# A change to a kernel

A Trainium2 kernel in raw Bass. Each change is traced through the code before it is run; then its result is given, and at the end why.

## The inputs

From the reference program:

~~~python
kernel_name = 'mk_metaformer_d2_conv_nchw96_r2_6967a9'
~~~

The reference program's inputs, by name, type and shape:

~~~text
x: float32 [4, 48, 64, 64]
L0_conv_in_w: float32 [96, 48]
L0_conv_in_b: float32 [96]
L0_conv_dw_w: float32 [96, 1, 3, 3]
L0_conv_dw_b: float32 [96]
L0_conv_x_proj_weight: float32 [4, 5, 96]
L0_conv_dt_projs_weight: float32 [4, 96, 3]
L0_conv_dt_projs_bias: float32 [4, 96]
L0_conv_A_logs: float32 [384, 1]
L0_conv_Ds: float32 [384]
L0_conv_ln_w: float32 [96]
L0_conv_ln_b: float32 [96]
L0_conv_out_w: float32 [48, 96]
L0_conv_out_b: float32 [48]
L0_ffn_W1: float32 [192, 48]
L0_ffn_b1: float32 [192]
L0_ffn_W2: float32 [48, 192]
L0_ffn_b2: float32 [48]
L1_conv_in_proj_w: float32 [192, 48]
L1_conv_conv2d_w: float32 [96, 1, 3, 3]
L1_conv_m_in_proj_w: float32 [192, 96]
L1_conv_m_conv1d_w: float32 [96, 1, 3]
L1_conv_m_conv1d_b: float32 [96]
L1_conv_m_x_proj_w: float32 [38, 96]
L1_conv_m_dt_proj_w: float32 [96, 6]
L1_conv_m_dt_proj_b: float32 [96]
L1_conv_m_A_log: float32 [96, 16]
L1_conv_m_D: float32 [96]
L1_conv_m_out_proj_w: float32 [96, 96]
L1_conv_out_proj_w: float32 [48, 96]
L1_ffn_W1: float32 [192, 48]
L1_ffn_b1: float32 [192]
L1_ffn_W2: float32 [48, 192]
L1_ffn_b2: float32 [48]
~~~

## The kernel

This version passes the check below. Parts that the changes do not touch are left out, as marked.

~~~python
from contextlib import ExitStack
import concourse.bass as bass
from concourse import mybir
F32 = mybir.dt.float32
BF16 = mybir.dt.bfloat16
F16 = mybir.dt.float16
F8 = mybir.dt.float8e5
ALU = mybir.AluOpType
ACT = mybir.ActivationFunctionType
B, C, H, W = 4, 48, 64, 64
T = H * W
DI = 96
K4 = 4
R0 = 3
NS = 16
R1 = 6
P = 128
J = DI // 32
ROWS = 8
CH = ROWS * W
NCH = T // CH
TC = 1024
# ... lines 23 to 29 stand in the diff
NCS = T // CS
LEAD = 4
def done(i):
# ... lines 33 to 42 stand in the diff
def clear_past(pool, past):
    for sem in past:
        pool.sem_clear(sem)
def bcast(ap, n):
    return ap.unsqueeze(1).broadcast_to([ap.shape[0], n, ap.shape[1]])
class Mem:
    def __init__(self, nc, scope, sems):
        self.nc, self.scope, self.sems = nc, scope, sems
    def sb(self, name, shape, dtype=F32):
        return self.scope.enter_context(self.nc.sbuf_tensor(name, shape, dtype))
    def ps(self, name, shape, dtype=F32):
        return self.scope.enter_context(self.nc.psum_tensor(name, shape, dtype))
    def sem(self, name):
# ... lines 56 to 61 left out
class Weights:
    def __init__(self, nc, m, D, G, ps, ps_dt, ps_low):
        self.nc, self.D, self.G, self.ps_dt, self.ps_low = nc, D, G, ps_dt, ps_low
# ... lines 65 to 76 left out
        self.dtw = m.sb("dtw", [B * R0 + 1, J * K4 * P])
        self.dt_parts = [m.sb(f"dt_part{i}", [B * R0 + 1, J * K4 * P], BF16) for i in range(3)]
# ... lines 79 to 84 left out
        self.first = [(G["pack_norm"][:], D["pack_norm"])]
# ... lines 86 to 104 left out
    def act_alog(self, act):
        act.wait_ge(self.loaded, 16 * (len(self.loads) + J))
        for n in range(4):
            rows = slice(32 * n, 32 * n + 32)
            self.nc.scalar.activation(self.G["a1"][rows], self.R["l1_alog"][rows, :, n::4], ACT.Exp).then_inc(self.alog_exp, 1)
        self.nc.scalar.activation(self.G["ln1"][:], self.G["eps"][:, 2:3], ACT.Ln).then_inc(self.alog_exp, 1)
    def sp_first(self, sp):
        for dst, src in self.first:
# ... lines 113 to 124 left out
    def sp_scan(self, sp):
        sp.wait_ge(self.stored, 16 * 6)
        wdt, dtw0, loaded = self.G["scan_w"], self.D["dtw0"], self.G["scan_w_loaded"]
        for g, part in enumerate(W_PARTS):
            sp.dma_start(wdt[DTR * g:DTR * g + DTR].rearrange("r j k p -> r (j k p)"), dtw0[part, 0:DTR, :]).then_inc(loaded, 16)
# ... lines 130 to 142 left out
    def pool_shape(self, pool):
        nc, G, R, n = self.nc, self.G, self.R, 0
# ... lines 145 to 155 left out
        for j in range(J):
            rows = slice(32 * j, 32 * j + 32)
# ... lines 158 to 161 left out
            for first, at in ((2, 0), (0, NS)):
                nc.gpsimd.tensor_copy(G["wdt"][rows, DI + at:DI + at + NS].rearrange("p (g i) -> p g i", g=2),
                                      xbc[:, first:first + 2, :]).then_inc(self.shaped, 1)
# ... lines 165 to 170 left out
    def pe_bias(self, pe):
        pe.wait_ge(self.loaded, 16 * (len(self.loads) + J))
        for j in range(J):
            last = self.nc.tensor.matmul(self.ps, self.out0[:, j, 0, :], self.lnb[:, j:j + 1],
                                         start=(j == 0), stop=(j == J - 1))
        last.then_inc(self.bias_mm, 1)
# ... lines 177 to 187 left out
    def dve_make(self, dve):
        nc, G, made, cast = self.nc, self.G, self.made, self.cast
# ... lines 190 to 197 left out
        nc.vector.tensor_tensor(G["out0_bias"][:], self.ps, self.outb[:], ALU.add).then_inc(made, 1)
# ... lines 199 to 210 left out
class Norm:
    def __init__(self, nc, m, G, tag, eps, q, sq, rs):
        self.nc, self.G, self.eps, self.q, self.sq, self.rs = nc, G, eps, q, sq, rs
        self.centred, self.squared, self.var, self.log, self.rstd = (
            m.sem(f"{tag}_{x}") for x in ("centred", "squared", "var", "log", "rstd"))
    def pe_centre(self, src, s):
        for p in range(2):
            last = self.nc.tensor.matmul(self.q[s][:, p, :], self.G["cmat"][:], src[:, p, :], start=True, stop=True)
        last.then_inc(self.centred, 1)
# ... lines 220 to 222 left out
    def pe_var(self, pe, i, s):
        pe.wait_ge(self.squared, i + 1)
        for p in range(2):
            last = self.nc.tensor.matmul(self.q[s][:, 2 + p, :], self.G["omat"][:], self.sq[s][:, p, :],
                                         start=True, stop=True)
        last.then_inc(self.var, 1)
    def act_rstd(self, act, i, s):
        act.wait_ge(self.var, i + 1)
        self.nc.scalar.activation(self.rs[s][:], self.q[s][:, 2:4, :], ACT.Ln,
                                  bias=self.G["eps"][:, self.eps:self.eps + 1]).then_inc(self.log, 1)
        act.wait_ge(self.log, i + 1)
        self.nc.scalar.activation(self.rs[s][:], self.rs[s][:], ACT.Exp, scale=-0.5).then_inc(self.rstd, 1)
# ... lines 235 to 240 left out
FFN_CHAIN = {"centre": 1.1, "square": 0.8, "var": 1.1, "rstd": 1.4, "quantise": 0.8, "hid0": 0.7, "hid16_0": 1.1,
             "hid1": 0.7, "hid16_1": 1.1, "hid8": 2.3, "out": 1.1, "out16": 0.8, "add": 1.3}
class Ffn:
    def __init__(self, nc, m, G, layer, q, sq, rs):
        self.nc, self.G, self.layer, self.q = nc, G, layer, q
# ... lines 246 to 251 left out
        self.x_ready, self.biased, self.hid8, self.out_mm, self.out16, self.outb, self.done = (
            m.sem(f"f{layer}_{x}") for x in ("x_ready", "biased", "hid8", "out_mm", "out16", "outb", "done"))
    def dve_quantise(self, dve, i, s):
        self.norm.dve_scale(dve, i, s, self.x8[s][:]).then_inc(self.x_ready, 1)
    def pe_hidden(self, pe, i, s, p):
# ... lines 257 to 262 left out
        for u in range(4):
            last = self.nc.tensor.matmul(self.q[s][0:DI, u, :], w1[:, u, :], self.x8[s][:, p, :],
                                         start=True, stop=True)
        last.then_inc(self.hid[p], 1)
    def act_hidden(self, act, i, s, p):
        act.wait_ge(self.hid[p], i + 1)
        self.nc.scalar.activation(self.h16[s][:, 4 * p:4 * p + 4, :], self.q[s][0:DI, :, :],
                                  ACT.Identity).then_inc(self.hid16[p], 1)
# ... lines 271 to 278 left out
    def dve_hidden(self, dve, i, s):
# ... lines 280 to 282 left out
        for half in range(2):
            self.nc.vector.tensor_scalar(h[:, :, half, :], h[:, :, half, :], b1[:, half:half + 1], 0.0,
                                         ALU.add, ALU.max).then_inc(self.biased, 1)
# ... lines 286 to 288 left out
    def pe_out(self, pe, i, s):
# ... lines 290 to 292 left out
        for p in range(2):
            for hf in range(2):
                for bl in range(2):
                    rows, u = slice(64 * bl, 64 * bl + 64), 2 * bl + hf
                    last = self.nc.tensor.matmul(self.q[s][rows, p, :], w2[:, u, rows], self.h8[s][:, 4 * p + u, :],
                                                 start=(hf == 0), stop=(hf == 1))
        last.then_inc(self.out_mm, 1)
    def act_out(self, act, i, s):
        act.wait_ge(self.out_mm, i + 1)
        self.nc.scalar.activation(self.o16[s][:], self.q[s][:, 0:2, :], ACT.Identity).then_inc(self.out16, 1)
    def dve_out(self, dve, i, s, x):
        b2 = self.G[f"b2_{self.layer}"]
        dve.wait_ge(self.out16, i + 1)
        self.nc.vector.tensor_scalar(self.o16[s][:], self.o16[s][:], b2[:, 0:1], None, ALU.add).then_inc(self.outb, 1)
        dve.wait_ge(self.outb, i + 1)
        self.nc.vector.tensor_tensor(x, x, self.o16[s][:], ALU.add).then_inc(self.done, 1)
# ... lines 309 to 322 left out
    sp.dma_start(tile, src[:, :, tokens(i, size)].rearrange("b d t -> d b t")).then_inc(sem, 16)
def store_dense(sp, dst, tile, i, sem, size=CH):
    sp.dma_start(dst[:, :, tokens(i, size)].rearrange("b d t -> d b t"), tile[:]).then_inc(sem, 16)
def load_pack(sp, tile, src, i, sem, size=CH):
    sp.dma_start(tile[:], src[:, :, tokens(i, size)].rearrange("j p t -> p j t")).then_inc(sem, 16)
def store_pack(sp, dst, tile, i, sem, size=CH):
    sp.dma_start(dst[:, :, tokens(i, size)].rearrange("j p t -> p j t"), tile[:]).then_inc(sem, 16)
def load_unpacked(sp, tile, src, i, sem, size=CH):
    for j in range(J):
        sp.dma_start(tile[32 * j:32 * j + 32, :, :],
                     src[j, :, tokens(i, size)].rearrange("(b d) t -> d b t", b=B)).then_inc(sem, 16)
def store_unpacked(sp, dst, tile, i, sem, size=CH):
    for j in range(J):
        sp.dma_start(dst[j, :, tokens(i, size)].rearrange("(b d) t -> d b t", b=B),
                     tile[32 * j:32 * j + 32, :, :]).then_inc(sem, 16)
def in_flight(eng, *stages, slots=SLOTS, chunks=NCS):
    def steps(i0, first, exists):
        for c in first:
            for ahead, stage in stages:
                if exists(c + ahead):
                    stage(eng, i0 + c + ahead, (c + ahead) % slots)
    steps(0, range(-slots, 0), lambda i: i >= 0)
    with eng.Fori(0, chunks // slots - 1) as turn:
        steps(slots * turn, range(slots), lambda i: True)
    steps(chunks - slots, range(slots), lambda i: i < slots)
def stages_of(chain, slots=SLOTS, **stages):
    turn = sum(chain.values()) / slots
    start, place = 0, {"load": (slots, 0.5 * turn)}
    for name, length in chain.items():
        place[name] = (slots - 1 - int(start // turn), start % turn)
        start += length
    return [(place[name][0], stage) for name, stage in sorted(stages.items(), key=lambda item: place[item[0]][1])]
def chunk_pairs(eng, step):
    with eng.Fori(0, NCH // 2 - 1) as pair:
        for s in range(2):
            step(2 * pair + s, s, True)
    for s in range(2):
        step(NCH - 2 + s, s, False)
def dma_done(i, s, n, slots=2):
    return (i - s) * (n // slots) + n
def over_pairs(eng, n, back, step):
    def run(i0, parts, first=False, last=False):
        for mth in parts:
            def at(d):
                c, part = divmod(mth + d, n)
                return None if first and c < 0 or last and c >= 2 else (i0 + c, c % 2, part)
            step(at)
    run(0, range(back), first=True)
    with eng.Fori(0, NCH // 2 - 1) as pair:
        run(2 * pair, range(back, 2 * n + back))
    run(NCH - 2, range(back, 2 * n + back), last=True)
def take(*stages):
    def step(at):
        for d, stage in stages:
            if at(-d) is not None:
                stage(*at(-d))
    return step
class Conv:
    def __init__(self, nc, m, tag, pairs, inner, taps, cv, q, q1):
        self.nc, self.pairs, self.inner, self.taps, self.cv, self.q, self.q1 = nc, pairs, inner, taps, cv, q, q1
        self.low, self.acc = ([m.sb(f"{tag}_{n}{r}", [DI, CH]) for r in range(2)] for n in ("low", "acc"))
        self.inner_mm, self.low_out, self.pair_mm, self.tap, self.tapped = (
            m.sem(f"{tag}_{n}") for n in ("inner_mm", "low_out", "pair_mm", "tap", "tapped"))
    def lead_pe(self, pe):
        lead(pe, self.inner_mm, self.pair_mm)
    def lead_dve(self, dve):
        lead(dve, self.tap, self.tapped)
    def inner_of(self, pe, s, b, u):
        rows, at = (slice(0, C + 1), 2 * W) if b % 2 == 0 else (slice(64, CIN), W)
        pe.wait_ge(self.low_out, freed(u))
        self.nc.tensor.matmul(self.q1[b % 2][:], self.inner[rows, :], self.cv[s][rows, b, at:at + CH],
                              start=True, stop=True).then_inc(self.inner_mm, 1)
    def products(self, pe, s, b, u):
# ... lines 396 to 399 left out
        pe.wait_ge(self.tapped, freed(u))
        out = self.q[r][:].rearrange("d (r w) -> d r w", w=W)
        src = self.cv[s][0:CIN, b, 0:CH].rearrange("c (r w) -> c r w", w=W)
        for tap in (1, 0, 2):
            o, i = COLUMNS[tap]
            last = self.nc.tensor.matmul(out[:, :, o], self.pairs[:, tap, :], src[:, :, i], start=(tap == 1), stop=(tap == 2))
        last.then_inc(self.pair_mm, 1)
    def copy_low(self, act, b, u):
        act.wait_ge(self.inner_mm, done(u))
        act.wait_ge(self.tapped, freed(u))
        self.nc.scalar.activation(self.low[b % 2][:], self.q1[b % 2][:], ACT.Identity).then_inc(self.low_out, 1)
    def add_taps(self, dve, b, u):
# ... lines 412 to 415 left out
        for k, tap in enumerate((1, 0, 2)):
# ... lines 417 to 420 left out
            self.nc.vector.scalar_tensor_tensor(acc[:, :, o], low[:, :, i], self.taps[:, tap:tap + 1], before[:, :, o],
                                                ALU.mult, ALU.add).then_inc(self.tap if k < 2 else self.tapped, 1)
COLUMNS = ((slice(1, W), slice(0, W - 1)), (slice(0, W), slice(0, W)), (slice(0, W - 1), slice(1, W)))
# ... lines 424 to 430 left out
def front0_phase(nc, D, G, sems, past):
    with ExitStack() as scope:
# ... lines 433 to 439 left out
        def bank(s, half):
            return qn[s][0:DI, 2 * half:2 * half + 2, :].rearrange("d a t -> d (a t)")
# ... lines 442 to 468 left out
        def _(sp):
# ... lines 470 to 497 left out
            def store_bc(i):
# ... lines 499 to 501 left out
                for name, rows in (("dt0", slice(0, B * K4 * R0)), ("bc0", slice(64, DI))):
# ... lines 503 to 523 left out
            for s in range(2):
                sp.wait_ge(stored[s], (NCH // 2) * nst)
        @block.tensor
        def _(pe):
            conv.lead_pe(pe)
            lead(pe, proj, norm.centred)
            pe.wait_ge(weights.consts, 16 * len(weights.first))
# ... lines 531 to 545 left out
            def project(u):
                i, b = u // B, u % B
                s = i % 2
                if b == 0:
                    pe.wait_ge(left, freed(i))
                pe.wait_ge(act_z, done(u))
                last = nc.tensor.matmul(q[s], G["l0_xproj"][:, b, :], z[s][:, b, :], start=(b == 0), stop=(b == B - 1))
                if b == B - 1:
                    last.then_inc(proj, 1)
# ... lines 555 to 559 left out
            for u in range(UNITS + 2):
# ... lines 561 to 564 left out
                if norm_at(u) is not None:
                    centre(norm_at(u))
                if norm_at(u - 1) is not None:
# ... lines 568 to 572 left out
        def _(act):
            act.preload_act_table_set(LOG_EXP_SET)
            lead(act, conv.low_out, act_z, hi, mid)
            weights.act_load(act)
            act.wait_ge(weights.consts, 16 * len(weights.first))
            def silu(u):
# ... lines 579 to 583 left out
                nc.scalar.activation(z[s][:, b, :], conv.acc[b % 2][:], ACT.Silu, bias=G["l0_dwb"][:, 0:1]).then_inc(act_z, 1)
            def split_hi(i):
# ... lines 586 to 588 left out
                nc.scalar.activation(bc[i % 2][:, 0, :], q[i % 2], ACT.Identity).then_inc(hi, 1)
            def split_mid(i):
                act.wait_ge(left, done(i))
                nc.scalar.activation(bc[i % 2][:, 1, :], rest[i % 2][:], ACT.Identity).then_inc(mid, 1)
# ... lines 593 to 598 left out
            act.preload_act_table_set(SILU_SET)
            act.wait_ge(weights.early_loaded, 16 * len(weights.early))
            for u in range(UNITS + 4):
# ... lines 602 to 609 left out
                if norm_at(u) is not None:
                    norm.act_square(act, norm_at(u), 0)
                if norm_at(u - 1) is not None:
                    act.preload_act_table_set(LOG_EXP_SET)
# ... lines 614 to 616 left out
                    act.preload_act_table_set(SILU_SET)
        @block.vector
        def _(dve):
            conv.lead_dve(dve)
            lead(dve, left, lo)
            def scale(n):
# ... lines 623 to 625 left out
            def taps(u):
                dve.wait_ge(act_z, freed(u))
# ... lines 628 to 636 left out
            for n in range(AHEAD):
                scale(n)
            weights.dve_conv(dve)
            for u in range(UNITS + 4):
                if norm_at(u - 2) is not None:
                    scale(norm_at(u - 2))
                if u < UNITS:
                    taps(u)
                if u >= 3 and (u - 3) % B == B - 1:
                    split_left((u - 3) // B)
                if u >= 4 and (u - 4) % B == B - 1:
                    split_lo((u - 4) // B)
                if u == PREPARE + 1:
                    weights.dve_make(dve)
def scan0_phase(nc, D, G, sems, past):
    with ExitStack() as scope:
        m = Mem(nc, scope, sems)
        z = [m.sb(f"b_z{r}", [P, T]) for r in range(2)]
        yrow, ycol = (m.sb(f"b_{n}", [P, T]) for n in ("yrow", "ycol"))
        dtx = [m.sb(f"b_dt{k}", [BIAS_ROW + 3, T], BF16) for k in range(K4)]
        bcx = m.sb("b_bc", [DI, T], BF16)
# ... lines 658 to 676 stand in the diff
        block = scope.enter_context(nc.Block())
        def seen(tile, col, piece, parts=1, part=0):
            size = T // NTC // parts
            start = piece * (T // NTC) + part * size
            if not col:
                return tile[:, start:start + size]
            return tile.rearrange("p (h w) -> p w h", h=H)[:, start // H:(start + size) // H, :]
        def seen_rows(tile, col, piece, v):
            if not col:
                return seen(tile, col, piece, TC // CH, v)
            start = (piece * TC + v * CH) // H
            return tile.rearrange("p (h w) -> p h w", h=H)[:, :, start:start + CH // H]
        def by_rows(ap, col):
            return ap.rearrange("p (w h) -> p h w", h=H) if col else ap
        def by_column(ap, col):
            return ap.rearrange("p (w h) -> p w h", h=H) if col else ap
        def half(i, v):
            return 2 * i + v + 1 + LEAD
        def in_order(back):
            return ((0, 1), (1, 0)) if back else ((0, 0), (1, 1))
        def adds_done(j, st):
            return (n - NTC) * j + max(0, st + 1 - NTC) + LEAD
        @block.sync
        def _(sp):
            def load_dt(k):
                for g, part in enumerate(X_PARTS):
                    sp.dma_start(dtx[k][DTR * g:DTR * g + DTR, :], D["dt0"][part, DTR * k:DTR * k + DTR, :]).then_inc(dt_loaded[k], 16)
                sp.dma_start(dtx[k][BIAS_ROW:BIAS_ROW + 3, :], D["ones"].broadcast_to([3, T])).then_inc(dt_loaded[k], 16)
            def load_z(j):
                sp.dma_start(z[j % 2][:], D["z0"][j]).then_inc(z_loaded[j % 2], 16)
            def store(j):
                for c in range(NTC):
                    piece = steps[3 * NTC + c][3]
                    sp.wait_ge(added, adds_done(j, 3 * NTC + c))
                    sp.nop(nofuse=True)
                    part = slice(piece * TC, piece * TC + TC)
                    sp.dma_start(D["y0"][j, :, part], yrow[:, part]).then_inc(y_stored, 16)
            sp.sem_inc(y_stored, 16 * NTC)
            load_dt(order[0][0])
            load_z(0)
            sp.dma_start(bcx[:], D["bc0"].rearrange("a r t -> (a r) t")).then_inc(bc_loaded, 16)
            for k, _, _ in order[1:]:
                load_dt(k)
            load_z(1)
            for j in range(J):
                if j + 2 < J:
                    sp.wait_ge(u_ready, j * n + n + LEAD)
                    load_z(j + 2)
                store(j)
            sp.wait_ge(y_stored, 16 * NTC * (J + 1))
            sp.nop(nofuse=True)
# ... lines 728 to 742 stand in the diff
                k, col, back, piece, first = steps[st]
                v = in_order(back)[o][1]
# ... lines 745 to 808 stand in the diff
                dve.wait_ge(b_mm, half(i, o))
                nc.vector.tensor_tensor(u[s][:, part], u[s][:, part], q_b[:], ALU.mult).then_inc(driven, 1)
            def scan(i, s, back, first):
                way = slice(None, None, -1) if back else slice(None)
                dve.wait_ge(driven, half(i, 1))
                dve.wait_ge(da_ready, done(i))
                dve.wait_ge(scanned, done(i - 1))
                dve.wait_ge(read, half(i - 2, 1))
                carried = 0.0 if first else h[1 - s][:, 0:1] if back else h[1 - s][:, TC - 1:TC]
                nc.vector.tensor_tensor_scan(h[s][:, way], q_a[s][:, way], u[s][:, way], carried,
                                             ALU.mult, ALU.add).then_inc(scanned, 1)
            def times_c(j, st, o):
                i, s, piece = j * n + st, st % 2, steps[st][3]
                v = in_order(steps[st][2])[o][1]
                part = slice(v * CH, v * CH + CH)
                dve.wait_ge(scanned, done(i))
                dve.wait_ge(c_mm, half(i, o))
                if st < NTC:
                    dve.wait_ge(merged, NTC * j + LEAD)
                    at = piece * TC + v * CH
                    nc.vector.tensor_tensor(ycol[:, at:at + CH], h[s][:, part], q_c[:], ALU.mult).then_inc(read, 1)
# ... lines 830 to 844 stand in the diff
            dve.wait_ge(a_loaded, 32)
# ... lines 846 to 855 stand in the diff
            clear_past(pool, past)
            def merge(j, m, c):
                rows = slice(c * TC // W, (c + 1) * TC // W)
                part = yrow[:, c * TC:c * TC + TC].rearrange("p (h w) -> p h w", w=W)
                if m == 0:
                    pool.wait_ge(y_begun, NTC * j + NTC)
                    pool.wait_ge(added, adds_done(j, 2 * NTC - 1))
                nc.gpsimd.tensor_tensor(part, part, ycol[:].rearrange("p (w h) -> p h w", w=W)[:, rows, :],
                                        ALU.add).then_inc(merged, 1)
            for i in range(J * n + 2):
                j, st = divmod(i, n)
                if j < J:
                    s = st % 2
# ... lines 869 to 877 stand in the diff
                    s = st % 2
                    k, col, back, piece, first = steps[st]
                    pool.wait_ge(read, half(i - 2, 1))
                    if not col:
                        m, odd = divmod(st - 2 * NTC, 2)
                        if odd == 0:
                            merge(j, m, steps[3 * NTC + m][3])
                        pool.wait_ge(merged, NTC * j + m + 1 + LEAD)
                    y = (yrow, ycol)[col][:, piece * TC:piece * TC + TC]
                    pool.wait_ge(added, adds_done(j, st - 1))
                    nc.gpsimd.tensor_tensor(y, y, g[s][:], ALU.add).then_inc(added, 1)
def load_cv_unit(eng, D, G, v, loaded):
# ... lines 890 to 893 left out
    eng.dma_start(cva[0:C + 1, :], xpad[b, :, row:row + ROWS + 2, :].rearrange("c r w -> c (r w)")).then_inc(loaded, 16)
    eng.dma_start(cva[64:64 + C + 1, 0:CH],
                  xpad[b, :, row + 1:row + 1 + ROWS, :].rearrange("c r w -> c (r w)")).then_inc(loaded, 16)
    eng.dma_start(cvb[0:C + 1, :],
                  xpad[b, :, row + 2:row + 2 + ROWS, :].rearrange("c r w -> c (r w)")).then_inc(loaded, 16)
    eng.dma_start(cvb[64:64 + C + 1, :].rearrange("c (r w) -> c r w", w=W)[:, :, 0:W - 1],
                  xpad[b, :, row + 2:row + 2 + ROWS, 1:W]).then_inc(loaded, 16)
def back0_phase(nc, D, G, sems, past):
    with ExitStack() as scope:
# ... lines 903 to 918 left out
        def _(pool):
            for s in range(SLOTS):
                nc.gpsimd.memset(xin[s][:], 0.0).then_inc(zeroed, 1)
            lead(pool, sum_half, y_summed, sq_half, sq_summed)
# ... lines 923 to 926 left out
            def add_three(src, s, i, half, whole):
                nc.gpsimd.tensor_tensor(ys[s][:], src[s][:, 0, :], src[s][:, 1, :], ALU.add).then_inc(half, 1)
                pool.wait_ge(half, done(i))
                nc.gpsimd.tensor_tensor(ys[s][:], ys[s][:], src[s][:, 2, :], ALU.add).then_inc(whole, 1)
            def y_sum(pool, i, s):
                pool.wait_ge(loaded[s], dma_done(i, s, 48, SLOTS))
                pool.wait_ge(var, freed(i, SLOTS))
# ... lines 934 to 944 left out
        def _(sp):
# ... lines 946 to 948 left out
            def load(sp, i, s):
                sp.wait_ge(x1, freed(i, SLOTS))
# ... lines 951 to 970 left out
        def _(pe):
            lead(pe, mean, var, proj, norm.centred, ffn.norm.centred)
            def y_mean(pe, i, s):
                pe.wait_ge(y_summed, done(i))
                pe.wait_ge(xn_ready, freed(i, SLOTS))
# ... lines 976 to 979 left out
            def project(pe, i, s):
                pe.wait_ge(normed, done(i))
                for j in range(J):
                    for p in range(2):
                        rows = slice(64 * p, 64 * p + 64)
                        last = nc.tensor.matmul(q[s][:, 1 + 2 * p, :], G["out0"][rows, j, p, :], y[s][rows, j, :],
                                                start=(j == 0), stop=(j == J - 1))
                last.then_inc(proj, 1)
# ... lines 988 to 997 left out
        def _(act):
            act.preload_act_table_set(LOG_EXP_SET)
# ... lines 1000 to 1003 left out
            def y_rstd(act, i, s):
                act.wait_ge(var, done(i))
                nc.scalar.activation(yrs[s][:], q[s][:, 1, :], ACT.Ln, bias=G["eps"][:, 0:1]).then_inc(log, 1)
                act.wait_ge(log, done(i))
                nc.scalar.activation(yrs[s][:], yrs[s][:], ACT.Exp, scale=-0.5).then_inc(rstd, 1)
# ... lines 1009 to 1012 left out
        def _(dve):
# ... lines 1014 to 1020 left out
            def add_x(dve, i, s):
                dve.wait_ge(proj, done(i))
                dve.wait_ge(stored[s], dma_done(i, s, 32, SLOTS))
                nc.vector.scalar_tensor_tensor(x[s][:], q[s][:, 1:4:2, :], G["out0_bias"][:, 0:1], xin[s][:], ALU.add,
                                               ALU.add).then_inc(x1, 1)
            def add(dve, i, s):
# ... lines 1027 to 1037 left out
def mid1_phase(nc, D, G, sems, past):
    with ExitStack() as scope:
# ... lines 1040 to 1055 left out
        q_a = m.ps("m_qa", [P, J, CH])
        q_c = m.ps("m_qc", [P, CH])
# ... lines 1058 to 1066 left out
        cv_loaded, gt_stored, dldu_stored, dlb_loaded, bt_loaded, y_stored = (
# ... lines 1068 to 1072 left out
        def exists(v):
            return 0 <= v < UNITS
# ... lines 1075 to 1078 left out
        def steps(k):
            return 0 <= k < 4 * UNITS
        @block.gpsimd
        def _(pool):
# ... lines 1083 to 1090 left out
            def drive(k):
                if not steps(k):
                    return
                u, n = divmod(k, 4)
                if n == 0:
                    pool.wait_ge(bt_loaded[u % 2], 64 * (u // 2 + 1))
                    pool.wait_ge(dlb_loaded[u % 2], 64 * (u // 2 + 1))
                if k >= 3:
                    pool.wait_ge(scanned, 3 * (k - 3) + 3)
                nc.gpsimd.tensor_tensor(ub[k % 3][:], dlb[u % 2][:, J:2 * J, :], bcast(bt[u % 2][:, n, :], J),
                                        ALU.mult).then_inc(ub_ready, 1)
            def conv_sum(v):
# ... lines 1103 to 1107 left out
                nc.gpsimd.tensor_tensor(acc[:], tp[0][:], tp[1][:], ALU.add).then_inc(summed, 1)
                pool.wait_ge(summed, 2 * v + 1)
                nc.gpsimd.tensor_tensor(acc[:], acc[:], tp[2][:], ALU.add).then_inc(summed, 1)
# ... lines 1111 to 1117 left out
            def du_of(v):
                if not exists(v):
                    return
                pool.wait_ge(delta, v + 1)
                nc.gpsimd.tensor_tensor(dldu[v % 2][:, 1, :], dldu[v % 2][:, 0, :], xm[v % 4][0:DI, :],
                                        ALU.mult).then_inc(du_ready, 1)
            def step(t, s, k):
                if s == 0:
                    rounding(t + 2)
                if s == 2:
                    du_of(t + 2)
                drive(k + 2)
                if s == 1:
                    conv_sum(t + 3)
            turns(step)
        @block.sync
        def _(sp):
# ... lines 1135 to 1140 left out
            def store_gate(v):
                if not exists(v):
                    return
                part, b = unit(v)
                sp.wait_ge(gt_ready, v + 1)
                sp.dma_start(D["gate1"][b, :, part], gt[v % 2][:]).then_inc(gt_stored[v % 2], 16)
# ... lines 1147 to 1177 left out
            def store_y(v):
                if not exists(v):
                    return
                part, b = unit(v)
                sp.wait_ge(y_ready, v + 1)
                sp.dma_start(D["y1"][b, :, part], yo[v % 2][:]).then_inc(y_stored[v % 2], 16)
            def step(t, s, k):
                if s == 0:
                    store_rows(t + 2)
                if s == 1:
                    store_y(t - 1)
                    if t + 6 >= 2:
                        load_cv(t + 6)
                if s == 2:
                    store_drive(t + 2)
                    store_gate(t + 4)
                if s == 3:
                    load_rows(t + 2)
                    load_drive(t + 2)
            turns(step)
            for r in range(2):
                sp.wait_ge(gt_stored[r], 16 * (UNITS // 2))
                sp.wait_ge(y_stored[r], 16 * (UNITS // 2))
        @block.tensor
        def _(pe):
# ... lines 1203 to 1226 left out
            def gate_of(v):
# ... lines 1228 to 1231 left out
                if v >= 2:
                    pe.wait_ge(delta, v - 1)
# ... lines 1234 to 1249 left out
            def dt_of(v):
                if not exists(v):
                    return
                pe.wait_ge(xm_ready, v + 1)
                if v == 0:
                    pe.wait_ge(zeroed, NZ)
                pe.wait_ge(gt_ready, min(v + 2, UNITS))
                nc.tensor.matmul(q_g[:], G["wdt"][:], xm[v % 4][:], start=True, stop=True).then_inc(dt_mm, 1)
            def c_of(k):
# ... lines 1259 to 1262 left out
                if k >= 1:
                    pe.wait_ge(read, k)
                nc.tensor.matmul(q_c[:], G["selc"][DI:P, 4 * n:4 * n + 4, :], bcr[u % 4][DI:P, :], start=True, stop=True).then_inc(c_mm, 1)
# ... lines 1266 to 1270 left out
            def add_up(k):
# ... lines 1272 to 1274 left out
                pe.wait_ge(read, k + 1)
                if n == 0 and u >= 1:
                    pe.wait_ge(y_ready, u)
                for j in range(J):
                    last = nc.tensor.matmul(q_y[32 * j:32 * j + 32, :], G["seld"][:], g[k % 2][:, j, :],
                                            start=(n == 0), stop=(n == 3))
                last.then_inc(added, 1)
            def step(t, s, k):
                if s == 0:
                    z_of(t + 3)
                    skip_of(t - 1)
                if s == 1:
                    conv_low(t + 4)
                    gate_of(t + 4)
                if s == 2:
                    u_of(t + 4)
                    dt_of(t + 3)
                if s == 3:
                    conv_pairs(t + 5)
                c_of(k)
                add_up(k - 1)
            turns(step)
        @block.scalar
        def _(act):
            def window(a, b):
# ... lines 1300 to 1312 left out
                if exists(b):
# ... lines 1314 to 1321 left out
                    nc.scalar.activation(xm[b % 4][0:DI, :], acc[:], ACT.Silu, bias=G["l1_c1b"][:, 0:1]).then_inc(xm_ready, 1)
                act.preload_act_table_set(LOG_EXP_SET)
            def u_of(v):
# ... lines 1325 to 1331 left out
                if v >= 4:
                    act.wait_ge(u_out, v - 3)
                    nc.scalar.activation(u1[r][:, 0:2], u1[(v - 4) % HIST][:, CH:CH + 2], ACT.Identity).then_inc(tail, 1)
# ... lines 1335 to 1337 left out
                nc.scalar.activation(u1[r][:, 2:2 + CH], q_m[:], ACT.Identity).then_inc(u_out, 1)
            def taps(v):
# ... lines 1340 to 1346 left out
                for k in range(3):
                    nc.scalar.activation(tp[k][:], u1[v % HIST][:, k:k + CH], ACT.Identity,
                                         scale=G["l1_c1w"][:, k:k + 1]).then_inc(taps_out, 1)
            def rows_out(v):
                if not exists(v):
                    return
                act.wait_ge(dt_mm, v + 1)
                if v >= 4:
                    act.wait_ge(c_mm, 4 * (v - 4) + 4)
                    act.wait_ge(brow_stored[v % 4], 16 * (v // 4))
                nc.scalar.activation(bcr[v % 4][DI:P, :], q_g[DI:P, :], ACT.Identity).then_inc(bc_out, 1)
            def small(v):
# ... lines 1359 to 1361 left out
                if v >= 1:
                    act.wait_ge(corr, 2 * v)
                    act.wait_ge(delta, v)
                act.wait_ge(dt_mm, v + 1)
                nc.scalar.activation(ab[:], q_g[0:DI, :], ACT.Abs).then_inc(soft, 1)
                act.wait_ge(soft, n + 1)
                nc.scalar.activation(ab[:], ab[:], ACT.Exp, scale=-1.0).then_inc(soft, 1)
            def log(v):
# ... lines 1370 to 1374 left out
                nc.scalar.activation(w[:], ab[:], ACT.Identity, bias=one).then_inc(soft, 1)
                nc.scalar.activation(ep[:], ab[:], ACT.Identity, bias=less).then_inc(soft, 1)
                act.wait_ge(soft, n + 3)
                nc.scalar.activation(wm[:], w[:], ACT.Identity, bias=minus_one).then_inc(soft, 1)
                nc.scalar.activation(lw[:], w[:], ACT.Ln).then_inc(soft, 1)
            def decay(k):
                if not steps(k):
                    return
                u, n = divmod(k, 4)
                if n == 0:
                    act.wait_ge(dlb_loaded[u % 2], 64 * (u // 2 + 1))
                for j in range(J):
                    if k >= 1:
                        act.wait_ge(scanned, 3 * (k - 1) + j + 1)
                    nc.scalar.activation(q_a[:, j, :], dlb[u % 2][:, j, :], ACT.Exp,
                                         scale=G["a1"][:, j, n:n + 1]).then_inc(da, 1)
            def keep(k):
                if not steps(k):
                    return
                act.wait_ge(scanned, 3 * k + 3)
                nc.scalar.activation(state[:, k % NS, :], h[k % 3][:, :, CH - 1], ACT.Identity).then_inc(kept, 1)
            def step(t, s, k):
                decay(k + 1)
                keep(k)
                if s == 1:
                    window(t + 4, t + 3)
                if s == 2:
                    u_of(t + 4)
                    small(t + 3)
                if s == 3:
                    log(t + 3)
                if s == 0:
                    rows_out(t + 2)
                    taps(t + 3)
            turns(step)
        @block.vector
        def _(dve):
            dve.wait_ge(zeroed, NZ)
            def scans(k):
# ... lines 1414 to 1416 left out
                if k >= 3:
                    dve.wait_ge(read, k - 2)
                    dve.wait_ge(kept, k - 2)
                for j in range(J):
                    dve.wait_ge(da, 3 * k + j + 1)
                    nc.vector.tensor_tensor_scan(h[k % 3][:, j, :], q_a[:, j, :], ub[k % 3][:, j, :],
                                                 state[:, k % NS, j:j + 1], ALU.mult, ALU.add).then_inc(scanned, 1)
            def times_c(k):
                if not steps(k):
                    return
                dve.wait_ge(scanned, 3 * k + 3)
                dve.wait_ge(c_mm, k + 1)
                if k >= 2:
                    dve.wait_ge(added, k - 1)
                nc.vector.tensor_tensor(g[k % 2][:], h[k % 3][:], bcast(q_c[:], J), ALU.mult).then_inc(read, 1)
# ... lines 1432 to 1438 left out
            def softplus(v):
# ... lines 1440 to 1445 left out
            def step(t, s, k):
                scans(k)
                if s == 1:
                    outputs(t - 1)
                times_c(k - 1)
                if s == 0:
                    softplus(t + 2)
            turns(step)
def back1_phase(nc, D, G, sems, past):
    with ExitStack() as scope:
# ... lines 1456 to 1490 left out
        def _(pe):
            lead(pe, inner, proj, ffn.norm.centred)
            def inner_proj(pe, i, s):
                pe.wait_ge(loaded[s], dma_done(i, s, 64, SLOTS))
                pe.wait_ge(ffn.done, freed(i, SLOTS))
                for b in range(B):
                    last = nc.tensor.matmul(q[s][0:DI, b, :], G["l1_mout"][:], y[s][:, b, :], start=True, stop=True)
                last.then_inc(inner, 1)
            def project(pe, i, s):
                pe.wait_ge(gated, done(i))
                for p in range(2):
                    for bl in range(2):
                        rows = slice(64 * bl, 64 * bl + 64)
                        last = nc.tensor.matmul(q[s][rows, p, :], G["l1_out"][:, bl, rows], y[s][:, 2 * p + bl, :],
# ... lines 1505 to 1517 left out
        def _(dve):
# ... lines 1519 to 1526 left out
            def add(dve, i, s):
# ... lines 1528 to 1548 left out
def place(pack, name):
    at = 0
# ... lines 1551 to 1576 left out
def build(nc, D):
    for name, shape, dtype in SCRATCH:
        D[name] = nc.dram_tensor(f"scratch_{name}", shape, dtype, kind="Internal").ap()
    with ExitStack() as whole:
        G = {name: whole.enter_context(nc.sbuf_tensor(f"k_{name}", shape, dtype)) for name, shape, dtype in KEPT}
# ... lines 1582 to 1587 left out
        scan_ahead, ahead = ExitStack(), ExitStack()
# ... lines 1589 to 1620 left out
def kernel(**inputs):
# ... lines 1622 to 1629 left out
    half = np.zeros((P, P), f32)
# ... lines 1631 to 1639 left out
    put["eps"] = np.tile(np.array([[1e-5, 1e-6, 1.0]], f32), (P, 1))
# ... lines 1641 to 1750 left out
~~~

## The check

Each version is built for the chip and then run in the instruction-level simulator with its race detector on. The run must end, and the outputs must be finite and agree with the reference within bounds. A version can fail by a data race, a semaphore race, a deadlock, NaN or inf, wrong values, a read of memory that it has not written, or a refusal by the build. The simulator fills memory that was never written with NaN and refuses most reads of bytes that still belong to an earlier tile.

## Change 1, to the kernel above

~~~diff
--- before.py
+++ after.py
@@ -23,7 +23,7 @@
 NTC = T // TC
 EPS5, EPS6 = 0, 1
 CIN = 113
-LOG_EXP_SET, LOG_SET, SILU_SET = "natural_log_exp_and_others", "natural_log", "silu_and_others"
+LOG_EXP_SET, SILU_SET, SOFTPLUS_SET = "natural_log_exp_and_others", "silu_and_others", "softplus"
 UNITS = NCH * B
 SLOTS = 4
 CS = 256
@@ -33,10 +33,7 @@
     return i + 1 + LEAD
 def freed(i, slots=2):
     return i + 1 - slots + LEAD
-RING = 4
-SCAN_LEAD = 3 * RING
-def scans_done(k, j):
-    return J * k + j + 1 + SCAN_LEAD
+DL = 4
 def lead(eng, *sems):
     for sem in sems:
         eng.sem_inc(sem, LEAD)
@@ -658,19 +655,21 @@
         wdt, a0, ds, w_loaded, a_loaded = (
             G[n] for n in ("scan_w", "scan_a", "scan_d", "scan_w_loaded", "scan_a_loaded"))
         dsum = m.sb("b_dsum", [P, J])
-        sp_l, dl, u, h, g = ([m.sb(f"b_{n}{s}", [P, TC]) for s in range(2)] for n in ("l", "dl", "u", "h", "g"))
+        dl = [m.sb(f"b_dl{s}", [P, TC]) for s in range(DL)]
+        u, h, g = ([m.sb(f"b_{n}{s}", [P, TC]) for s in range(2)] for n in ("u", "h", "g"))
         q_dt = m.ps("b_qdt", [P, TC])
         q_b, q_c = m.ps("b_qb", [P, CH]), m.ps("b_qc", [P, CH])
         q_a = [m.ps(f"b_qa{s}", [P, TC]) for s in range(2)]
-        (bc_loaded, y_begun, a_exp, a_ready, d_ready, dt_mm, b_mm, c_mm, absd, expd,
-         lnd, delta, da_ready, u_ready, driven, scanned, read, added, merged, y_stored) = (
+        (bc_loaded, y_begun, a_exp, a_ready, d_ready, dt_mm, b_mm, c_mm,
+         delta, da_ready, u_ready, driven, scanned, read, added, merged, y_stored) = (
             m.sem(f"b_{n}") for n in (
                 "bc_loaded", "y_begun", "a_exp", "a_ready", "d_ready",
-                "dt_mm", "b_mm", "c_mm", "absd", "expd", "lnd", "delta", "da_ready", "u_ready", "driven", "scanned",
+                "dt_mm", "b_mm", "c_mm", "delta", "da_ready", "u_ready", "driven", "scanned",
                 "read", "added", "merged", "y_stored"))
         order = [(1, 1, 0), (3, 1, 1), (0, 0, 0), (2, 0, 1)]
         steps = [(k, col, back, NTC - 1 - c if back else c, c == 0) for k, col, back in order for c in range(NTC)]
         n = len(steps)
+        last = J * n
         z_loaded = [m.sem(f"b_z_loaded{r}") for r in range(2)]
         dt_loaded = [m.sem(f"b_dt_loaded{k}") for k in range(K4)]
         nw = 16 * (len(W_PARTS) + 1)
@@ -728,15 +727,15 @@
         @block.tensor
         def _(pe):
             lead(pe, dt_mm, b_mm, c_mm)
-            def dt_of(j, st):
-                i, s = j * n + st, st % 2
+            def dt_of(i):
+                j, st = divmod(i, n)
                 k, col, back, piece, first = steps[st]
-                if st == 0:
+                if i == 0:
                     pe.wait_ge(w_loaded, nw)
                 if first:
                     pe.wait_ge(dt_loaded[k], 16 * (len(X_PARTS) + 1))
-                pe.wait_ge(delta, freed(i, 1))
                 for v in range(TC // CH):
+                    pe.wait_ge(delta, half(i - 1, v))
                     nc.tensor.matmul(by_rows(q_dt[:, v * CH:v * CH + CH], col), wdt[:, j, k, :],
                                      seen_rows(dtx[k][:], col, piece, v), start=True, stop=True).then_inc(dt_mm, 1)
             def spread(j, st, o, q, row, used, ready):
@@ -745,64 +744,68 @@
                 pe.wait_ge(used, half(j * n + st, o) - 1)
                 nc.tensor.matmul(by_rows(q[:], col), G["selbc0"][:, row + k, :],
                                  seen_rows(bcx[:], col, piece, v), start=True, stop=True).then_inc(ready, 1)
-            def turn(j, more):
-                for st in range(n + 1):
-                    for o in range(2):
-                        if st < n:
-                            spread(j, st, o, q_b, 0, driven, b_mm)
-                        if st > 0:
-                            spread(j, st - 1, o, q_c, K4, read, c_mm)
-                    if st + 2 < n:
-                        dt_of(j, st + 2)
-                    elif more and st < n:
-                        dt_of(j + 1, st + 2 - n)
-            dt_of(0, 0)
-            dt_of(0, 1)
+            def ahead(i, by):
+                if i + by < last:
+                    dt_of(i + by)
+            dt_of(0)
+            dt_of(1)
             pe.wait_ge(bc_loaded, 16)
-            for j in range(J - 1):
-                turn(j, True)
-            turn(J - 1, False)
+            for i in range(last + 1):
+                for o in range(2):
+                    if i < last:
+                        spread(i // n, i % n, o, q_b, 0, driven, b_mm)
+                    if i > 0:
+                        spread((i - 1) // n, (i - 1) % n, o, q_c, K4, read, c_mm)
+                    if o == 0 and i % 2 == 1:
+                        ahead(i, 2)
+                if i == 0:
+                    ahead(i, 2)
+                if i % 2 == 1:
+                    ahead(i, 3)
         @block.scalar
         def _(act):
             act.preload_act_table_set(LOG_EXP_SET)
-            lead(act, absd, expd, lnd, da_ready)
+            lead(act, delta, da_ready)
+            def delta_of(i):
+                s = i % DL
+                act.wait_ge(da_ready, freed(i, DL))
+                act.wait_ge(u_ready, freed(i, DL))
+                for v in range(TC // CH):
+                    part = slice(v * CH, v * CH + CH)
+                    act.wait_ge(dt_mm, half(i, v))
+                    nc.scalar.activation(dl[s][:, part], q_dt[:, part], ACT.Softplus).then_inc(delta, 1)
+            def decay(i):
+                j, k = i // n, steps[i % n][0]
+                act.wait_ge(delta, half(i, 1))
+                act.wait_ge(scanned, freed(i))
+                nc.scalar.activation(q_a[i % 2][:], dl[i % DL][:], ACT.Exp, scale=a0[:, j, k:k + 1]).then_inc(da_ready, 1)
+            def begin_y(j, c):
+                if c == 0:
+                    act.wait_ge(d_ready, 1)
+                    act.wait_ge(y_stored, 16 * NTC * j + 16 * NTC)
+                    act.wait_ge(z_loaded[j % 2], 16 * (j // 2) + 16)
+                piece = slice(c * TC, c * TC + TC)
+                nc.scalar.activation(yrow[:, piece], z[j % 2][:, piece], ACT.Identity, scale=dsum[:, j:j + 1]).then_inc(y_begun, 1)
             act.wait_ge(a_loaded, 32)
             nc.scalar.activation(a0[:], a0[:], ACT.Exp).then_inc(a_exp, 1)
+            act.preload_act_table_set(SOFTPLUS_SET)
+            delta_of(0)
+            delta_of(1)
             act.wait_ge(a_ready, 1)
-            for j in range(J):
-                for st in range(n + 1):
-                    if st > 0:
-                        i, s = j * n + st - 1, (st - 1) % 2
-                        act.wait_ge(delta, done(i))
-                        k = steps[st - 1][0]
-                        act.wait_ge(scanned, freed(i))
-                        nc.scalar.activation(q_a[s][:], dl[s][:], ACT.Exp, scale=a0[:, j, k:k + 1]).then_inc(da_ready, 1)
-                    if st < n:
-                        i, s = j * n + st, st % 2
-                        act.wait_ge(delta, freed(i))
-                        for v in range(TC // CH):
-                            part = slice(v * CH, v * CH + CH)
-                            act.wait_ge(dt_mm, half(i, v))
-                            nc.scalar.activation(sp_l[s][:, part], q_dt[:, part], ACT.Abs).then_inc(absd, 1)
-                        act.wait_ge(absd, half(i, 1))
-                        nc.scalar.activation(sp_l[s][:], sp_l[s][:], ACT.Exp, scale=-1.0).then_inc(expd, 1)
-                        act.wait_ge(expd, done(i))
-                        nc.scalar.activation(sp_l[s][:], sp_l[s][:], ACT.Ln, bias=G["eps"][:, 2:3]).then_inc(lnd, 1)
-                    if NTC <= st < 2 * NTC:
-                        if st == NTC:
-                            act.wait_ge(d_ready, 1)
-                            act.wait_ge(y_stored, 16 * NTC * j + 16 * NTC)
-                            act.wait_ge(z_loaded[j % 2], 16 * (j // 2) + 16)
-                        piece = slice((st - NTC) * TC, (st - NTC + 1) * TC)
-                        nc.scalar.activation(yrow[:, piece], z[j % 2][:, piece], ACT.Identity, scale=dsum[:, j:j + 1]).then_inc(y_begun, 1)
+            for i in range(0, last, 2):
+                act.preload_act_table_set(LOG_EXP_SET)
+                decay(i)
+                decay(i + 1)
+                if NTC <= i % n < 2 * NTC:
+                    begin_y(i // n, i % n - NTC)
+                    begin_y(i // n, i % n - NTC + 1)
+                if i + 2 < last:
+                    act.preload_act_table_set(SOFTPLUS_SET)
+                    delta_of(i + 2)
+                    delta_of(i + 3)
         @block.vector
         def _(dve):
-            lead(dve, delta, driven, scanned, read)
-            def delta_of(i, s):
-                dve.wait_ge(lnd, done(i))
-                dve.wait_ge(da_ready, freed(i))
-                dve.wait_ge(u_ready, freed(i))
-                nc.vector.scalar_tensor_tensor(dl[s][:], q_dt[:], 0.0, sp_l[s][:], ALU.max, ALU.add).then_inc(delta, 1)
+            lead(dve, driven, scanned, read)
             def drive(i, s, o, v):
                 part = slice(v * CH, v * CH + CH)
                 dve.wait_ge(u_ready, done(i))
@@ -830,15 +833,13 @@
                 else:
                     dve.wait_ge(added, adds_done(j, st - 2))
                     nc.vector.tensor_tensor(g[s][:, part], h[s][:, part], q_c[:], ALU.mult).then_inc(read, 1)
-            def turn(j, more):
+            def turn(j):
                 for st in range(n):
                     i, s = j * n + st, st % 2
                     for o, v in in_order(steps[st][2]):
                         drive(i, s, o, v)
                         if st > 0:
                             times_c(j, st - 1, o)
-                        if o == 0 and (st + 1 < n or more):
-                            delta_of(i + 1, 1 - s)
                     scan(i, s, steps[st][2], steps[st][4])
                 for o in range(2):
                     times_c(j, n - 1, o)
@@ -846,10 +847,8 @@
             nc.vector.reduce_sum(dsum[:], ds[:], mybir.AxisListType.X).then_inc(d_ready, 1)
             dve.wait_ge(a_exp, 1)
             nc.vector.tensor_scalar(a0[:], a0[:], -1.0, None, ALU.mult).then_inc(a_ready, 1)
-            delta_of(0, 0)
-            for j in range(J - 1):
-                turn(j, True)
-            turn(J - 1, False)
+            for j in range(J):
+                turn(j)
         @block.gpsimd
         def _(pool):
             lead(pool, u_ready, added, merged)
@@ -869,9 +868,9 @@
                     k, col, back, piece, first = steps[st]
                     if st == 0:
                         pool.wait_ge(z_loaded[j % 2], 16 * (j // 2) + 16)
-                    pool.wait_ge(delta, done(i))
+                    pool.wait_ge(delta, half(i, 1))
                     pool.wait_ge(scanned, freed(i))
-                    nc.gpsimd.tensor_tensor(by_column(u[s][:], col), by_column(dl[s][:], col),
+                    nc.gpsimd.tensor_tensor(by_column(u[s][:], col), by_column(dl[i % DL][:], col),
                                             seen(z[j % 2][:], col, piece), ALU.mult).then_inc(u_ready, 1)
                 j, st = divmod(i - 2, n)
                 if i >= 2 and st >= NTC:
~~~

### Trace

1. Hunks in order.
 - Constants: `LOG_SET` goes, `SOFTPLUS_SET = "softplus"` comes.
 - `RING`, `SCAN_LEAD` and `scans_done` go, `DL = 4` comes.
 - Storage: `sp_l` (2 tiles) and `dl` (2) become `dl` (4). Semaphores `absd`, `expd`, `lnd` go, and `last = J * n` comes.
 - PE: `dt_of(i)` waits on `delta` per half, and the order of `dt_of` calls changes.
 - ACT: `delta_of` writes `dl` with Softplus, `decay` and `begin_y` are split out, and steps run in pairs with table switches.
 - DVE: `delta_of` goes, and its lead on `delta` moves to ACT.
 - Pool: waits `half(i, 1)` on `delta` and reads `dl[i % DL]`.

2. Space. Before, there were five pairs of [P, 1024] fp32, ten tiles of 4 KiB. Now there are 4 + 6 = 10. PSUM is unchanged: `q_dt` 2 banks, `q_b` and `q_c` one each, `q_a` 2 × 2, in all 8. The space is level.

3. Do the values of `delta` still match? ACT leads it by 4 and each `delta_of(i)` adds two, so after part v it stands at 4 + 2i + v + 1, which is `half(i, v)`. PE's `dt_of(0)` waits for `half(-1, 0)` = 3 and `half(-1, 1)` = 4, both met by the lead. Pool and `decay` wait for `half(i, 1)`, the second half. All increments come from ACT, whose queue is strict FIFO in the Trainium skill's VectorE/ScalarE/GpSimd queue rule, so a half cannot be credited to another engine's increment. The last value is 4 + 96 = 100.

4. Is `q_dt` safe with one buffer? PE writes columns v·512 to v·512 + 511, one bank, after `pe.wait_ge(delta, half(i - 1, v))`. That count needs ACT's Softplus on the same `part` of step i−1 to be complete. ACT reads after `act.wait_ge(dt_mm, half(i, v))`, and `dt_mm` has lead 4 and two increments a step. The column view `by_rows` reorders inside the 512 columns only. DVE no longer touches `q_dt`. PE on one bank while ACT reads the other is no collision, since the skill's PSUM page puts the conflict at bank × quadrant.

5. Reuse of `dl` with four slots. `delta_of(i)` waits `da_ready >= freed(i, 4)` = i + 1. After `decay(i-4)` the count is 4 + (i − 4) + 1 = i + 1, so the reader on ACT is finished. `u_ready` has the same lead and one increment a step, so Pool's multiply of step i−4 has finished too. At i = 4 both want 5: `decay(0)` and Pool's step 0. Slot `i % DL` agrees on all three sides.

6. Read-after-write on ACT itself: `decay` reads `dl` after `act.wait_ge(delta, half(i, 1))`, an explicit completion wait. `q_a[i % 2]` is rewritten after `scanned >= freed(i)` = i + 3, reached by scan i−2. `a0` goes through Exp, `a_exp`, the DVE negation, `a_ready`; `act.wait_ge(a_ready, 1)` still stands before the first `decay`, though now after `delta_of(0)` and `delta_of(1)`, which do not use `a0`.

7. Waits that left with DVE's `delta_of`: `lnd`, `da_ready freed`, `u_ready freed`. The last two reappear on ACT. `drive` keeps `u_ready done(i)`, and `scan` keeps `driven`, `da_ready`, `scanned` and `read`. Pool's write of `u[s]` keeps `scanned >= freed(i)`. Nothing on DVE borrowed order from the removed op.

8. Are all `dt_of` issued in ascending order? The prologue gives 0 and 1, i = 0 gives 2, i = 1 gives 3 mid-step and 4 at the end, i = 3 gives 5 and 6, up to i = 45, which gives 47 and drops 48. At i = 47 both are out of range. Steps 0 to 47 come once each, as ACT consumes them.

9. Can PE and ACT block each other? At PE i = 1, `dt_of(3)` waits on delta of 2. ACT does `decay(0)`, `decay(1)` (scanned 3 and 4, from the lead) and then `delta_of(2)`, whose matmul went out at i = 0. `dt_of(4)` waits on `delta_of(3)`, which has its matmul. At i = 3, `dt_of(5)` waits on `delta_of(4)`, after `decay(3)`, which needs scan 1. Scan 1 needs b and c spreads of PE steps up to 1, already issued. In general, odd i asks for scan i−2, whose b and c spreads were issued by iteration i−2, ahead of this point.

10. Does DVE with Pool close a cycle? `times_c(st)` waits on additions up to st−2, which Pool makes after `u` of index st. That `u` needs delta of st and scan of st−2, both earlier. For step 6, delta comes from ACT pass 4 after `decay(5)`, so scan 3. Its matmul left PE at i = 3. No wait points forward.

11. `begin_y` now runs two pieces at i = 4 and two at i = 6. `y_begun` reaches 4 before Pool's first merge at index 10, whose `wait_ge(y_begun, 4)` depends only on ACT pass 6 (scan 5). For j = 1, pass 20 waits `y_stored` 128: the stores of j = 0, needing additions to step 15, made at Pool index 17. Delta of 17 came in pass 14 and scan 15 needs nothing from pass 20. The wait closes. For j = 2 it is 192 and `z_loaded[0]` 32, from `load_z(2)`.

12. Could `load_z(2)` overwrite `z[0]` while `begin_y(0, 3)` reads it? The load waits for all 16 `u` steps, and Pool passed `y_begun >= 4` at index 10, before `u` of 15. The order is closed through Pool.

13. Values. Softplus(x) equals max(x, 0) + ln(1 + exp(−|x|)), the removed expression, and `dtx` carries bias rows into the matmul as before. `decay` uses Exp with negative `a0` under `LOG_EXP_SET`, and each pair of Softplus calls follows `preload_act_table_set(SOFTPLUS_SET)`. The skill states that a function missing from the active set gives wrong results without a fault, so membership matters. It does not list a set named "softplus" nor its accuracy. Identity is used under `LOG_EXP_SET` and copy-like fillers are in every set. Three sets are printed, under the limit of 8.

14. Names removed: no printed line outside the diff uses `LOG_SET`, `RING` or `scans_done`. Left-out lines cannot decide this.

15. Weighing: semaphore counts, slots and orders close on every traced trip. The riskiest access is ACT's write into `dl[i % 4]` against Pool's read, closed by `act.wait_ge(u_ready, freed(i, DL))`. The remaining doubt is the builder's and simulator's acceptance of Softplus and its set name. The forecast is a pass.

Verdict before the run: it passes the check (chance of passing: 73 in 100).

### Result

The version deadlocked.

~~~text
DeadlockException: Deadlock detected!
simulate(): machine quiescent with 24 timeline(s) still parked — deadlock:
  core 0 I-1491: parked on SemWait { wait: SyncWait { sync_type: semaphore, id: 158, ant_name: Some("b_added"), wait_mode: sem_ge_imm, wait_value: Some(16), wait_reg: None }, receive_overhead_ns: 0 }
  core 0 I-1736: parked on SemWait { wait: SyncWait { sync_type: semaphore, id: 155, ant_name: Some("b_driven"), wait_mode: sem_ge_imm, wait_value: Some(37), wait_reg: None }, receive_overhead_ns: 29 }
  core 0 I-2319: parked on SemWait { wait: SyncWait { sync_type: semaphore, id: 149, ant_name: Some("b_dt_mm"), wait_mode: sem_ge_imm, wait_value: Some(43), wait_reg: None }, receive_overhead_ns: 8 }
[cut]
~~~

## Trying a fix

`b_driven` 37 is PE's `half(16, 1) - 1`: the second b spread of step 16 waits for the first `drive` of step 16. DVE's `turn(0)` still ends with `times_c(0, 15, 0)` and `times_c(0, 15, 1)` before that drive. The latter needs `c_mm` 36, whose spread PE now issues after the blocked b spread, so the cycle closes. The old PE `turn` finished both c spreads at `st == n`; the flat `for i in range(last + 1)` interleaves them with the next j. `b_dt_mm` 43 is ACT's `half(19, 0)`, and `b_added` 16 is SP's `adds_done(0, 15)`; both starve. The message is cut before DVE's line. A repair must issue both last c spreads before the next j's b spreads. PE is the place, since DVE's order is unchanged there; step 32 has the same slip.

~~~diff
--- before.py
+++ after.py
@@ -752,9 +752,12 @@
             pe.wait_ge(bc_loaded, 16)
             for i in range(last + 1):
+                if i > 0 and i % n == 0:
+                    for o in range(2):
+                        spread((i - 1) // n, n - 1, o, q_c, K4, read, c_mm)
                 for o in range(2):
                     if i < last:
                         spread(i // n, i % n, o, q_b, 0, driven, b_mm)
-                    if i > 0:
-                        spread((i - 1) // n, (i - 1) % n, o, q_c, K4, read, c_mm)
+                    if i % n > 0:
+                        spread(i // n, i % n - 1, o, q_c, K4, read, c_mm)
                     if o == 0 and i % 2 == 1:
                         ahead(i, 2)
~~~

At i = 16, 32 and 48 PE issues both c spreads first, as DVE consumes them; elsewhere the order stands. Each step keeps two b and two c spreads, so counts and buffers do not move. `dt_of(19)` comes at i = 17, after spreads that need only steps 15 and 16, and its delta of 18 needs scan 15, so ACT can proceed. The 128 wait on `y_stored` closes through Pool index 17. The remaining risk is Softplus values or a later race that the deadlock hid. Chance of passing: 86 in 100.

The patched version passed the check.

The run confirms the boundary cycle and its cure in the simulator; the patched version was not run on a chip. The outputs, computed with Softplus, agreed with the reference within bounds. The patch cures the fault and keeps the flat loop, with a drain at steps 16 and 32. It gives up the interleaving there of the last c spreads with the next b spreads. The words "A repair must issue both last c spreads before the next j's b spreads" ask for too much: on PE it is enough that the last c spread comes before the second b spread of the next j, since only that one waits for the next `drive`. Another place to mend is DVE's `turn(j)`, interleaving `times_c` of the last step with the next `drive`.

## Why change 1 failed

Two in-order queues that exchange single-buffered tiles must take the shared steps in compatible orders, or a wait cycle closes. This follows from the code; the Trainium skill's hang page names unsatisfiable waits as a cause of hangs. Before the change, PE and DVE both drained at the end of each j, so their orders agreed. The same waits should hang a chip too; that was not run.

The trace in hindsight. Step 10 went wrong: "No wait points forward." It followed additions, `u` and delta, but never set PE's `spread` order beside DVE's order at i = 16.

What step 9 says of the `dt_of` waits holds: when PE stands at an odd i, the spreads of iteration i−2 are out. It did not ask whether PE gets past the wait on `driven` inside a b spread, and that is where PE parked. Step 1 reduced the PE change to `dt_of` order and did not say that the per-j drain at `st == n` had gone. Step 7 listed the waits removed and kept, but not the order of DVE's `drive` and `times_c` against PE's queue.

Step 11 was also wrong in "The wait closes.": it counted on "additions to step 15", which need `times_c` of step 15 to finish.

Running the trips i = 15 and 16 on both queues would have closed the cycle on paper. Step 15's "on every traced trip" omitted that trip. Its forecast of a pass was wrong, and its remaining doubt, about Softplus, lay away from the fault: the patched version keeps Softplus and its set, and passed.

To carry over. When a nested per-group loop is flattened on one engine, run the group boundary on every engine that exchanges tiles with it, and check that the orders of the queues, with the buffers there are, still close no cycle of waits.
